# A change to a kernel

A Trainium2 kernel in raw Bass. Each change is traced through the code before it is run; then its result is given, and at the end why.

## The inputs

From the reference program:

~~~python
kernel_name = 'mk_gnn_preln_d2_gnn_r64_96c50f'
~~~

The reference program's inputs, by name, type and shape:

~~~text
x: float32 [50000, 128]
src: int32 [12500]
dst: int32 [12500]
edge_attr_128: float32 [12500, 128]
edge_weight1: float32 [12500, 1]
L0_gnn_W_in: float32 [128, 128]
L0_gnn_b_in: float32 [128]
L0_gnn_Wq: float32 [2, 128, 128]
L0_gnn_bq: float32 [2, 128]
L0_gnn_Wk: float32 [2, 128, 128]
L0_gnn_bk: float32 [2, 128]
L0_gnn_Wv: float32 [2, 128, 128]
L0_gnn_bv: float32 [2, 128]
L0_gnn_We: float32 [2, 1, 128]
L0_gnn_Wskip: float32 [2, 128, 128]
L0_gnn_bskip: float32 [2, 128]
L0_gnn_Wbeta: float32 [2, 384, 1]
L0_gnn_bn_gamma: float32 [2, 128]
L0_gnn_bn_beta: float32 [2, 128]
L1_gnn_u: float32 [64, 128]
L1_gnn_W1a: float32 [256, 256]
L1_gnn_b1a: float32 [256]
L1_gnn_W1b: float32 [256, 128]
L1_gnn_b1b: float32 [128]
L1_gnn_W2a: float32 [384, 256]
L1_gnn_b2a: float32 [256]
L1_gnn_W2b: float32 [256, 128]
L1_gnn_b2b: float32 [128]
~~~

## The kernel

This version passes the check below. Parts that the changes do not touch are left out, as marked.

~~~python
from collections import namedtuple
from contextlib import ExitStack, contextmanager
import concourse.bass as bass
from concourse import mybir
ALU = mybir.AluOpType
ACT = mybir.ActivationFunctionType
F32 = mybir.dt.float32
I32 = mybir.dt.int32
NODES, EDGES, D, HEADS, LAYERS = 50000, 12500, 128, 4, 2
HD = D // HEADS
TILE, TILES = 125, 4
CH = TILE * TILES
NCHUNK, ECHUNK = NODES // CH, EDGES // CH
# ... lines 14 to 21 left out
def made(k):
    return k + AHEAD + 1
def pipeline(eng, n, unroll, stages, peel=0):
    head = max(lag for lag, _ in stages) + peel
    turns = (n - head) // unroll
    def peeled(t):
        for lag, stage in stages:
            if 0 <= t - lag < n:
                stage(t - lag, (t - lag) % unroll, (t - lag) // unroll)
    for t in range(head):
        peeled(t)
    with eng.Fori(0, turns) as i:
        for s in range(unroll):
            for lag, stage in stages:
                d = head + s - lag
                stage(unroll * i + d, d % unroll, i + d // unroll)
    for t in range(head + unroll * turns, n + head - peel):
        peeled(t)
# ... lines 40 to 80 left out
def prepare(nc, a, w, scratch):
    with phase(nc, "prep") as ph, nc.Block() as block:
        loaded, ones_made, pool_made = ph.count("loaded"), ph.count("ones_made"), ph.count("pool_made")
# ... lines 84 to 101 left out
        psg = ph.ps("gate")
# ... lines 103 to 125 left out
                    load(t[:], a["L0_gnn_" + name].rearrange("l f -> f l"))
                load(beta3[:], a["L0_gnn_Wbeta"].rearrange("l (t f) o -> f l (t o)", t=3))
                load(ucol[:], a["L1_gnn_u"][0:1].rearrange("o f -> f o"))
                load(b2a[:], a["L1_gnn_b2a"].rearrange("(h f) -> f h", h=2))
                load(w.b1a[:], a["L1_gnn_b1a"].rearrange("(h f) -> f h", h=2))
                load(w.b1b[:], a["L1_gnn_b1b"].rearrange("(f o) -> f o", o=1))
            load(dsti[:], a["dst"].rearrange("(c p j) -> p c j", p=TILE, j=TILES))
            sp.wait_ge(pool_made, 1)
            c_last = ECHUNK - 1
            head = a["dst"][1:1 + c_last * CH]
            load(nxt[:, 0:c_last], head.rearrange("(c p j) -> p c j", p=TILE, j=TILES))
            tail = a["dst"][1 + c_last * CH:1 + c_last * CH + (TILE - 1) * TILES]
            load(nxt[0:TILE - 1, c_last], tail.rearrange("(p j) -> p j", j=TILES))
            load(nxt[TILE - 1:TILE, c_last, 0:TILES - 1], a["dst"][EDGES - TILES + 1:EDGES].rearrange("(o j) -> o j", o=1))
            sp.wait_ge(pool_made, 2)
            sp.dma_start(scratch.dst_pad[:, 0:1], minus1[:, 0:1]).then_inc(written, 16)
            sp.dma_start(scratch.dst_pad[:, EDGES + 1:EDGES + 2], minus1[:, 1:2]).then_inc(written, 16)
            sp.dma_start(scratch.dst_pad[:, 1:EDGES + 1], a["dst"].rearrange("(o e) -> o e", o=1)).then_inc(written, 16)
            sp.wait_ge(pool_made, 4)
            sp.dma_start(scratch.node_map.rearrange("(p n) w -> p (n w)", p=TILE), ident_map[:].rearrange("p n w -> p (n w)")).then_inc(written, 16)
            for c in range(ECHUNK):
                sp.dma_start(scratch.edge_row[c * CH:(c + 1) * CH].rearrange("(p j) w -> p (j w)", j=TILES),
                             edge_rows[:, c].rearrange("p j w -> p (j w)")).then_inc(written, 16)
            sp.wait_ge(dve_made, 99)
            sp.dma_start(scratch.end_index.rearrange("(c p j) -> p c j", p=TILE, j=TILES), endi[:]).then_inc(written, 16)
            sp.wait_ge(written, 16 * (5 + ECHUNK))
        all_loaded = 16 * len(n_loads)
        @block.gpsimd
        def _(pool):
            pool.memset(nxt[:], -1).then_inc(pool_made, 1)
            pool.memset(minus1[:], -1).then_inc(pool_made, 1)
            pool.iota(ident_map[:], [[1, NODES // TILE], [0, MAPW]], base=0, channel_multiplier=NODES // TILE).then_inc(pool_made, 1)
            pool.iota(edge_rows[:], [[CH, ECHUNK], [1, TILES], [0, MAPW]], base=NODES, channel_multiplier=TILES).then_inc(pool_made, 1)
            pool.memset(ones[:], 1.0).then_inc(ones_made, 1)
            pool.memset(w.ident[:], 0.0).then_inc(ones_made, 1)
# ... lines 161 to 167 stand in the diff
        def _(dve):
            n = 0
            def after(ins):
                nonlocal n
                n += 1
# ... lines 173 to 179 stand in the diff
                after(dve.tensor_tensor(gate_cols[:, l, 0:1], beta3[:, l, 0:1], beta3[:, l, 2:3], ALU.add))
                after(dve.tensor_tensor(gate_cols[:, l, 1:2], beta3[:, l, 1:2], beta3[:, l, 2:3], ALU.subtract))
                after(dve.tensor_scalar(w.gate_out[:, l], ones[:], gate_cols[:, l, 0:1], None, ALU.mult))
                after(dve.tensor_scalar(gate_x[:, l], ones[:], gate_cols[:, l, 1:2], None, ALU.mult))
            dve.wait_ge(pe_made, 1)
            after(dve.tensor_copy(wskipT[:].rearrange("p l f -> p (l f)"), ps[:, 0:LAYERS * D]))
            dve.wait_ge(pe_made, 2)
            after(dve.tensor_copy(w.gate_h[:].rearrange("p l f -> p (l f)"), psg[:, 0:LAYERS * D]))
            after(dve.tensor_copy(w.gate_b[:], psg[:, LAYERS * D:LAYERS * D + LAYERS]))
            after(dve.tensor_scalar(w.gate_bh[:], w.gate_b[:], 0.5, None, ALU.mult))
            after(dve.tensor_tensor(w.b2u[:], psg[:, 300:302], b2a[:], ALU.add))
            d, e = dsti[:].rearrange("p c j -> p (c j)"), nxt[:].rearrange("p c j -> p (c j)")
            after(dve.tensor_tensor(f1[:], d, e, ALU.not_equal))
            after(dve.scalar_tensor_tensor(out=f2[:], in0=d, scalar=float(-NOWHERE), in1=f1[:], op0=ALU.add, op1=ALU.mult))
            after(dve.tensor_scalar(endi[:].rearrange("p c j -> p (c j)"), f2[:], float(NOWHERE), None, ALU.add))
            dve.sem_inc(dve_made, 99 - n)
        @block.tensor
        def _(pe):
            pe.wait_ge(loaded, all_loaded)
            pe.wait_ge(ones_made, 6)
            for l in range(LAYERS):
                last = pe.transpose(ps[:, l * D:(l + 1) * D], w.Wskip[:, l], w.ident[:])
            last.then_inc(pe_made, 1)
            pe.wait_ge(dve_made, 4 * LAYERS + 1)
            for l in range(LAYERS):
                pe.matmul(psg[:, l * D:(l + 1) * D], wskipT[:, l], gate_x[:, l], start=True, stop=True)
                pe.matmul(psg[:, LAYERS * D + l:LAYERS * D + l + 1], gate_x[:, l], w.bskip[:, l:l + 1], start=True, stop=True)
            for h in range(2):
                last = pe.matmul(psg[:, 300 + h:301 + h], w2u[:, h * 128:(h + 1) * 128], ucol[:], start=True, stop=True)
            last.then_inc(pe_made, 1)
def norm_stats(dve, x, st, stats_made):
    for j in range(x.shape[1]):
        last = dve.bn_stats(st[:, j], x[:, j])
    last.then_inc(stats_made, 1)
def norm_aggr(dve, st, mv, stats_seen, aggr_made):
    dve.sem_inc(stats_seen, 1)
    for j in range(st.shape[1]):
        last = dve.bn_aggr(mv[:, j], st[:, j])
    last.then_inc(aggr_made, 1)
def norm_bias(dve, nb, mv, rstd, sem):
    dve.scalar_tensor_tensor(out=nb, in0=mv[:, :, 0], scalar=-1.0, in1=rstd, op0=ALU.mult, op1=ALU.mult).then_inc(sem, 1)
def norm_relu(act, xn, x, rstd, nb, sem):
    for j in range(x.shape[1]):
        last = act.activation(xn[:, j], x[:, j], ACT.Relu, bias=nb[:, j:j + 1], scale=rstd[:, j:j + 1])
    last.then_inc(sem, 1)
def to_T(pe, ps, rows, ident, sem):
    for j in range(TILES):
        last = pe.transpose(ps[:, j * TILE:(j + 1) * TILE], rows[:, j], ident[0:TILE, 0:TILE])
    last.then_inc(sem, 1)
def to_rows(pe, ps, t, ident, ordered, sem):
    for j in range(TILES):
        last = pe.transpose(ps[0:TILE, j * D:(j + 1) * D], tile_cols(t, j, ordered), ident[:])
    last.then_inc(sem, 1)
def dense_first(nc, a, w, scratch):
    U = 4
    with phase(nc, "first") as ph:
        x = ph.sb("x", [TILE, U, TILES, D])
        xn = ph.sb("xn", [TILE, 2, TILES, D])
# ... lines 238 to 252 left out
        names = "stats seen aggr eps rstd nb xn xT h0 w_in h1 xz sig y ystats".split()
        m = Group(**{n: ph.stage(n + "_made") for n in names})
        with nc.Block() as block:
# ... lines 256 to 272 left out
            def _(dve):
# ... lines 274 to 281 left out
                def bias(k, q, r):
# ... lines 283 to 285 left out
                def make_h1(k, q, r):
                    dve.wait_ge(m.w_in, made(k))
                    dve.wait_ge(m.xz, made(k - U))
                    dve.wait_ge(h1_stored[q], 16 * r + 16)
                    dve.tensor_scalar(h1[:, q], psW[q % 2][:, 0:CH], w.b_in[:, 0:1], 0.0, ALU.add, ALU.max).then_inc(m.h1, 1)
                def make_y(k, q, r):
                    dve.wait_ge(m.sig, made(k))
                    dve.wait_ge(m.ystats, made(k - U))
                    dve.wait_ge(y_stored[q], 16 * r + 16)
                    dve.scalar_tensor_tensor(out=y[:, q], in0=psX[q % 2][:, 0:CH], scalar=w.bskip[:, 0:1],
                                             in1=sig[:, q % 2], op0=ALU.add, op1=ALU.mult).then_inc(m.y, 1)
                def ystats(k, q, r):
                    dve.wait_ge(m.y, made(k))
                    dve.bn_stats(w.ystats[:, bass.ds(k * 6, 6)], y[:, q]).then_inc(m.ystats, 1)
                pipeline(dve, NCHUNK, U, [(1, bias), (0, stats), (4, make_h1), (0, aggr), (6, make_y), (7, ystats)])
            @block.gpsimd
            def _(pool):
                def make_rstd(k, q, r):
                    pool.wait_ge(m.aggr, made(k))
                    pool.wait_ge(m.xn, made(k - 2))
                    pool.tensor_tensor(ve[:, q % 2], mv[:, q % 2, :, 1], w.eps[0:TILE, 0:TILES], ALU.add).then_inc(m.eps, 1)
                    pool.wait_ge(m.eps, made(k))
                    pool.tensor_tensor(rstd[:, q % 2], ve[:, q % 2], w.power[0:TILE, 0:TILES], ALU.pow).then_inc(m.rstd, 1)
                pipeline(pool, NCHUNK, U, [(0, make_rstd)])
            @block.tensor
            def _(pe):
# ... lines 312 to 319 left out
                def skip(k, q, r):
# ... lines 321 to 323 left out
                    pe.matmul(psX[q % 2][:, 0:CH], w.Wskip[:, 0], h1[:, q], start=True, stop=True).then_inc(m.xz, 1)
                pipeline(pe, NCHUNK, U, [(0, turn), (1, first), (3, skip)])
            @block.scalar
            def _(act):
# ... lines 328 to 331 left out
                def make_h0(k, q, r):
                    act.wait_ge(m.xT, made(k))
                    act.wait_ge(m.w_in, made(k - 2))
                    act.activation(h0[:, q % 2], psT[q % 2][:, 0:CH], ACT.Identity).then_inc(m.h0, 1)
                def make_sig(k, q, r):
                    act.wait_ge(m.xz, made(k))
                    act.wait_ge(m.y, made(k - 2))
                    act.activation(sig[:, q % 2], psZ[q % 2][:, 0:CH], ACT.Sigmoid, bias=w.gate_b[:, 0:1]).then_inc(m.sig, 1)
                pipeline(act, NCHUNK, U, [(0, make_xn), (1, make_h0), (4, make_sig)])
def batch_norm_params(nc, w, l):
    with phase(nc, f"bn{l}") as ph, nc.Block() as block:
# ... lines 343 to 349 left out
        def _(dve):
# ... lines 351 to 356 left out
            after(dve.bn_aggr(agg[:, 0], w.ystats[:]))
            after(dve.bn_aggr(agg[:, 1], w.wends[:]))
            after(dve.bn_aggr(agg[:, 2], w.ends[:]))
            after(dve.tensor_tensor(sq[:], agg[:, :, 0], agg[:, :, 0], ALU.mult))
            after(dve.tensor_tensor(sq[:], sq[:], agg[:, :, 1], ALU.add))
            after(dve.tensor_tensor(tmp[:, 0:1], agg[:, 1, 0:1], agg[:, 2, 0:1], ALU.subtract))
            after(dve.scalar_tensor_tensor(out=tmp[:, 1:2], in0=tmp[:, 0:1], scalar=ratio, in1=agg[:, 0, 0:1], op0=ALU.mult, op1=ALU.add))
            after(dve.tensor_tensor(tmp[:, 2:3], sq[:, 2:3], sq[:, 1:2], ALU.subtract))
            after(dve.scalar_tensor_tensor(out=tmp[:, 3:4], in0=tmp[:, 2:3], scalar=ratio, in1=sq[:, 0:1], op0=ALU.mult, op1=ALU.add))
            after(dve.tensor_tensor(tmp[:, 4:5], tmp[:, 1:2], tmp[:, 1:2], ALU.mult))
# ... lines 367 to 369 left out
            after(dve.tensor_tensor(w.bn[:, 0:1], w.gamma[:, l:l + 1], rs[:, 1:2], ALU.mult))
            after(dve.tensor_tensor(tmp[:, 6:7], tmp[:, 1:2], w.bn[:, 0:1], ALU.mult))
            after(dve.tensor_tensor(w.bn[:, 1:2], w.beta[:, l:l + 1], tmp[:, 6:7], ALU.subtract))
        @block.gpsimd
        def _(pool):
            pool.wait_ge(done, 12)
            pool.tensor_tensor(rs[:, 1:2], rs[:, 0:1], w.power[:, 0:1], ALU.pow).then_inc(pool_done, 1)
def dense_second(nc, a, w, scratch):
    U = 4
    with phase(nc, "second") as ph:
# ... lines 380 to 392 left out
        m = Group(**{n: ph.stage(n + "_made") for n in "bn h2 turned rows xz sig y ystats".split()})
        with nc.Block() as block:
# ... lines 395 to 418 left out
            def _(act):
                def bn(k, q, r):
                    act.wait_ge(y_loaded[q], 16 * r + 16)
                    act.wait_ge(m.h2, made(k - 2))
                    act.activation(act1[:, q % 2], yin[:, q], ACT.Relu, bias=w.bn[:, 1:2], scale=w.bn[:, 0:1]).then_inc(m.bn, 1)
# ... lines 424 to 428 left out
                def make_sig(k, q, r):
                    act.wait_ge(m.xz, made(k))
                    act.wait_ge(m.y, made(k - 2))
                    act.activation(sig[:, q % 2], psZ[q % 2][:, 0:CH], ACT.Sigmoid, bias=w.gate_b[:, 1:2]).then_inc(m.sig, 1)
                pipeline(act, NCHUNK, U, [(0, bn), (2, make_rows), (2, make_sig)])
            @block.vector
            def _(dve):
                def make_h2(k, q, r):
# ... lines 437 to 439 left out
                    dve.wait_ge(m.xz, made(k - U))
                    dve.tensor_tensor(h2[:, q], act1[:, q % 2], hin[:, q], ALU.add).then_inc(m.h2, 1)
                def make_y(k, q, r):
                    dve.wait_ge(m.sig, made(k))
                    dve.wait_ge(m.ystats, made(k - U))
                    dve.wait_ge(y_stored[q], 16 * r + 16)
                    dve.scalar_tensor_tensor(out=y[:, q], in0=psX[q % 2][:, 0:CH], scalar=w.bskip[:, 1:2],
                                             in1=sig[:, q % 2], op0=ALU.add, op1=ALU.mult).then_inc(m.y, 1)
                def ystats(k, q, r):
                    dve.wait_ge(m.y, made(k))
                    dve.bn_stats(w.ystats[:, bass.ds(k * 6, 6)], y[:, q]).then_inc(m.ystats, 1)
                pipeline(dve, NCHUNK, U, [(0, make_h2), (3, make_y), (4, ystats)])
            @block.tensor
            def _(pe):
# ... lines 454 to 457 left out
                def skip(k, q, r):
                    pe.wait_ge(m.y, made(k - 2))
                    pe.matmul(psZ[q % 2][:, 0:CH], w.gate_h[:, 1], h2[:, q], start=True, stop=True)
                    pe.matmul(psX[q % 2][:, 0:CH], w.Wskip[:, 1], h2[:, q], start=True, stop=True).then_inc(m.xz, 1)
                pipeline(pe, NCHUNK, U, [(0, turn), (0, skip)])
def dense_last(nc, a, w, scratch, out):
    U = 8
    with phase(nc, "last") as ph:
# ... lines 466 to 487 left out
        names = "bn h3 turned x1 x1b stats seen aggr eps rstd nb xn xT g hidden hid0 hid1 o_ps o"
        m = Group(**{n: ph.stage(n + "_made") for n in names.split()})
        with nc.Block() as block:
# ... lines 491 to 520 left out
            def _(act):
                def bn(k, q, r):
# ... lines 523 to 525 left out
                    act.activation(act1[:, q % 2], yin[:, q4], ACT.Relu, bias=w.bn[:, 1:2], scale=w.bn[:, 0:1]).then_inc(m.bn, 1)
# ... lines 527 to 530 left out
                def make_g(k, q, r):
                    act.wait_ge(m.xT, made(k))
                    act.wait_ge(m.hidden, made(k - 2))
                    act.activation(g[:, q % 2], psT[:, 0:CH], ACT.Identity).then_inc(m.g, 1)
                def make_hid0(k, q, r):
                    act.wait_ge(m.hidden, made(k))
                    act.wait_ge(m.o_ps, made(k - 2))
                    act.activation(hid[:, q % 2, 0], psH[q % 2][0][:, 0:CH], ACT.Relu, bias=w.b2u[:, 0:1]).then_inc(m.hid0, 1)
                pipeline(act, NCHUNK, U, [(3, make_xn), (0, bn), (4, make_g), (6, make_hid0)])
            @block.gpsimd
            def _(pool):
                def make_rstd(k, q, r):
                    pool.wait_ge(m.aggr, made(k))
                    pool.wait_ge(m.xn, made(k - 2))
                    pool.tensor_tensor(ve[:, q % 2], mv[:, q % 2, :, 1], w.eps[0:TILE, 0:TILES], ALU.add).then_inc(m.eps, 1)
                    pool.wait_ge(m.eps, made(k))
                    pool.tensor_tensor(rstd[:, q % 2], ve[:, q % 2], w.power[0:TILE, 0:TILES], ALU.pow).then_inc(m.rstd, 1)
# ... lines 548 to 553 left out
            def _(dve):
# ... lines 555 to 576 left out
                def bias(k, q, r):
# ... lines 578 to 591 left out
                pipeline(dve, NCHUNK, U, [(3, bias), (0, make_h3), (2, make_x1), (8, make_o), (2, stats), (6, make_hid1), (2, aggr)])
# ... lines 593 to 635 left out
def edge_first(nc, a, w, scratch):
    U = 4
    N2 = 2 * TILES
    with phase(nc, "efirst") as ph:
# ... lines 640 to 651 left out
        cont = ph.sb("cont", [128, 2, CH])
# ... lines 653 to 665 left out
        names = "stats aggr_seen aggr eps rstd nb xn xT h0 w_in h1d h1s xz sig yw cont begun cnt rcnt ywn ywstats init"
        m = Group(**{n: ph.stage(n + "_made") for n in names.split()})
        per = 16 * 3 * TILES
        with nc.Block() as block:
# ... lines 670 to 703 left out
            def _(pool):
# ... lines 705 to 711 left out
                def make_rstd(k, q, r):
                    pool.wait_ge(m.aggr, made(k))
                    pool.wait_ge(m.xn, made(k - U))
                    pool.tensor_tensor(ve[:, q], mv[:, q, :, 1], w.eps[0:TILE, 0:N2], ALU.add).then_inc(m.eps, 1)
                    pool.wait_ge(m.eps, made(k))
                    pool.tensor_tensor(rstd[:, q], ve[:, q], w.power[0:TILE, 0:N2], ALU.pow).then_inc(m.rstd, 1)
                pipeline(pool, ECHUNK, U, [(0, fetch), (1, make_rstd)])
            @block.vector
            def _(dve):
                dve.memset(ones[:], 1.0)
                dve.memset(cnt[:, U - 1, CH - 1:CH], 0.0).then_inc(m.init, 1)
                dve.wait_ge(m.init, made(0))
# ... lines 724 to 731 left out
                def bias(k, q, r):
# ... lines 733 to 735 left out
                def make_h1(k, q, r):
                    dve.wait_ge(m.w_in, made(k))
                    dve.wait_ge(m.xz, made(k - U))
# ... lines 739 to 742 left out
                def make_cont(k, q, r):
                    dve.wait_ge(win_loaded[q], 16 * r + 16)
                    dve.wait_ge(m.ywn, made(k - 2))
                    dve.tensor_tensor(cont[:, q % 2], win[:, q, 2:CH + 2], win[:, q, 1:CH + 1], ALU.is_equal).then_inc(m.cont, 1)
                def count(k, q, r):
# ... lines 748 to 750 left out
                    dve.tensor_tensor_scan(cnt[:, q], begun[:], ones[:], cnt[:, (q - 1) % U, CH - 1:CH], ALU.mult, ALU.add).then_inc(m.cnt, 1)
# ... lines 752 to 754 left out
                def make_yw(k, q, r):
                    dve.wait_ge(m.sig, made(k))
                    dve.wait_ge(yw_stored[q], 16 * r + 16)
                    dve.scalar_tensor_tensor(out=yw[:, q], in0=psX[:, 0:CH], scalar=w.bskip[:, 0:1],
                                             in1=sig[:], op0=ALU.add, op1=ALU.mult).then_inc(m.yw, 1)
                    dve.wait_ge(m.yw, made(k))
                    dve.wait_ge(m.cont, made(k))
                    dve.wait_ge(m.ywstats, made(k - 1))
                    dve.scalar_tensor_tensor(out=ywn[:], in0=cont[:, q % 2], scalar=-1.0, in1=yw[:, q], op0=ALU.add, op1=ALU.mult).then_inc(m.ywn, 1)
                    dve.wait_ge(m.ywn, made(k))
                    dve.bn_stats(w.wends[:, bass.ds(k * 6, 6)], ywn[:]).then_inc(m.ywstats, 1)
                pipeline(dve, ECHUNK, U, [(1, bias), (0, stats), (0, aggr), (1, make_h1), (1, make_cont), (1, count), (1, make_yw)])
            @block.tensor
            def _(pe):
# ... lines 769 to 780 left out
                def skip(k, q, r):
# ... lines 782 to 784 left out
                    pe.matmul(psX[:, 0:CH], w.Wskip[:, 0], h1[:, q, 0], start=True, stop=True).then_inc(m.xz, 1)
                pipeline(pe, ECHUNK, U, [(0, turn), (0, first), (0, skip)])
            @block.scalar
            def _(act):
# ... lines 789 to 792 left out
                def make_h0(k, q, r):
                    act.wait_ge(m.xT, made(k))
                    act.wait_ge(m.w_in, made(k - 2))
                    act.activation(by_edge(h0[:, q % 2, 0]), by_tile(psT[0]), ACT.Identity)
                    act.activation(by_edge(h0[:, q % 2, 1]), by_tile(psT[1]), ACT.Identity).then_inc(m.h0, 1)
                def make_sig(k, q, r):
                    act.wait_ge(m.xz, made(k))
                    act.wait_ge(m.yw, made(k - 1))
                    act.activation(sig[:], psZ[:, 0:CH], ACT.Sigmoid, bias=w.gate_b[:, 0:1]).then_inc(m.sig, 1)
                pipeline(act, ECHUNK, U, [(0, make_xn), (0, make_h0), (0, make_sig)])
def map_sources(nc, a, scratch):
    U = 4
# ... lines 805 to 812 left out
        with nc.Block() as block:
            @block.sync
            def _(sp):
                ph.start(sp)
                def load(k, q, r):
                    hold(sp, ph.seen, taken, made(k - U))
                    sp.dma_start(si[:, q], index_slot(a["src"], k * CH)).then_inc(idx_loaded[q], 16)
                def store(k, q, r):
                    hold(sp, ph.seen, taken, made(k))
                    sp.dma_start(index_slot(scratch.src_row, k * CH), sr[:, q]).then_inc(stored[q], 16)
                pipeline(sp, ECHUNK, U, [(0, load), (2, store)])
                for q in range(U):
                    sp.wait_ge(stored[q], 16 + 16 * len(range(q, ECHUNK, U)))
            @block.gpsimd
            def _(pool):
                def fetch(k, q, r):
                    pool.wait_ge(idx_loaded[q], 16 * r + 16)
                    pool.wait_ge(taken, made(k - U))
                    gather(pool, ph.seen, rows[:, q], scratch.node_map, si[:, q], moved[q])
                pipeline(pool, ECHUNK, U, [(0, fetch)])
            @block.vector
            def _(dve):
                def take(k, q, r):
                    dve.wait_ge(moved[q], per * r + per)
                    dve.wait_ge(stored[q], 16 * r + 16)
                    dve.tensor_copy(sr[:, q], rows[:, q, :, 0]).then_inc(taken, 1)
                pipeline(dve, ECHUNK, U, [(0, take)])
def attention(nc, a, w, scratch, l):
    U = 4
    with phase(nc, f"att{l}") as ph:
        hd, hs = ph.sb("hd", [128, U, CH]), ph.sb("hs", [128, U, CH])
        ew = ph.sb("ew", [1, U, CH])
        win = ph.sb("win", [128, U, CH + 2], I32)
        qs, prod = ph.sb("qs", [128, 2, CH]), ph.sb("prod", [128, 2, CH])
        cont, apart = ph.sb("cont", [128, U, CH + 1]), ph.sb("apart", [128, 2, CH])
# ... lines 848 to 862 stand in the diff
            def _(sp):
                ph.start(sp)
                def load(k, q, r):
                    hold(sp, ph.seen, m.gated, made(k - U))
                    sp.dma_start(hd[:, q], cols_of(scratch.hdT, k * CH)).then_inc(in_loaded[q], 16)
                    sp.dma_start(hs[:, q], cols_of(scratch.hsT, k * CH)).then_inc(in_loaded[q], 16)
                    sp.dma_start(ew[:, q], a["edge_weight1"][bass.ds(k * CH, CH), :].rearrange("e o -> o e")).then_inc(in_loaded[q], 16)
                    hold(sp, ph.seen, m.cont, made(k - U))
                    sp.dma_start(win[:, q], edge_window(scratch, k * CH)).then_inc(in_loaded[q], 16)
                def store(k, q, r):
                    hold(sp, ph.seen, m.yn, made(k))
                    sp.dma_start(cols_of(scratch.ydT, k * CH), yn[:, q]).then_inc(yn_stored[q], 16)
                pipeline(sp, ECHUNK, U, [(0, load), (5, store)])
                for q in range(U):
                    sp.wait_ge(yn_stored[q], 16 + 16 * len(range(q, ECHUNK, U)))
            @block.tensor
            def _(pe):
                def qkv(k, q, r):
                    pe.wait_ge(in_loaded[q], 64 * r + 64)
                    pe.wait_ge(m.qs, made(k - 1))
                    pe.wait_ge(m.prod, made(k - 1))
                    pe.wait_ge(m.pv, made(k - 2))
                    pe.matmul(psQ[:, 0:CH], w.Wq[:, l], hd[:, q], start=True, stop=True)
                    pe.matmul(psK[:, 0:CH], w.Wk[:, l], hs[:, q], start=True, stop=False)
                    pe.matmul(psK[:, 0:CH], w.We[:, l], ew[:, q], start=False, stop=True)
                    pe.matmul(psV[q % 2][:, 0:CH], w.Wv[:, l], hs[:, q], start=True, stop=False)
                    pe.matmul(psV[q % 2][:, 0:CH], w.We[:, l], ew[:, q], start=False, stop=True).then_inc(m.qkv, 1)
                def score(k, q, r):
                    pe.wait_ge(m.prod, made(k))
                    pe.wait_ge(m.ex, made(k - 1))
                    pe.matmul(psA[:, 0:CH], w.heads[:], prod[:, q % 2], start=True, stop=True).then_inc(m.score, 1)
                def skip(k, q, r):
                    pe.wait_ge(m.dx, made(k - 1))
                    pe.wait_ge(m.th, made(k - 1))
                    pe.matmul(psX[:, 0:CH], w.Wskip[:, l], hd[:, q], start=True, stop=True)
                    pe.matmul(psZ[:, 0:CH], w.gate_h[:, l], hd[:, q], start=True, stop=False).then_inc(m.xz, 1)
# ... lines 899 to 919 stand in the diff
                    act.wait_ge(m.qkv, made(k))
                    act.wait_ge(m.prod, made(k - 2))
                    act.activation(qs[:, q % 2], psQ[:, 0:CH], ACT.Identity, bias=w.bq[:, l:l + 1]).then_inc(m.qs, 1)
                def exps(k, q, r):
                    act.wait_ge(m.ex, made(k))
                    act.wait_ge(m.num, made(k - 2))
                    act.activation(ee[:, q % 2].rearrange("p a e -> p (a e)"), ex[:, q % 2].rearrange("p a e -> p (a e)"), ACT.Exp).then_inc(m.ee, 1)
                def gate(k, q, r):
# ... lines 928 to 934 stand in the diff
                dve.memset(den[:, 1, CH - 1:CH], 0.0)
                dve.memset(num[:, 1, CH - 1:CH], 0.0).then_inc(m.init, 1)
                dve.wait_ge(m.init, made(0))
                def product(k, q, r):
                    s, p = q % 2, 1 - q % 2
                    dve.wait_ge(in_loaded[q], 64 * r + 64)
                    dve.tensor_tensor(cont[:, q], win[:, q, 1:CH + 2], win[:, q, 0:CH + 1], ALU.is_equal).then_inc(m.cont, 1)
                    dve.wait_ge(m.mx, made(k - 1))
                    dve.tensor_copy(mx[:, s, 0:1], mx[:, p, CH:CH + 1]).then_inc(m.mx0, 1)
                    dve.wait_ge(m.cont, made(k))
                    dve.tensor_scalar(apart[:, s], cont[:, q, 0:CH], -1.0, BIG, ALU.add, ALU.mult).then_inc(m.apart, 1)
                    dve.wait_ge(m.qs, made(k))
                    dve.wait_ge(m.score, made(k - 2))
                    dve.scalar_tensor_tensor(out=prod[:, s], in0=psK[:, 0:CH], scalar=w.bk[:, l:l + 1], in1=qs[:, s],
                                             op0=ALU.add, op1=ALU.mult).then_inc(m.prod, 1)
                def maximum(k, q, r):
                    s = q % 2
                    dve.wait_ge(m.score, made(k))
                    dve.wait_ge(m.apart, made(k))
                    dve.wait_ge(m.mx0, made(k))
                    dve.tensor_tensor_scan(mx[:, s, 1:CH + 1], apart[:, s], psA[:, 0:CH], mx[:, s, 0:1], ALU.add, ALU.max).then_inc(m.mx, 1)
                    dve.wait_ge(m.mx, made(k))
                    dve.wait_ge(m.ee, made(k - 2))
                    dve.tensor_tensor(ex[:, s, 1], psA[:, 0:CH], mx[:, s, 1:CH + 1], ALU.subtract)
                    dve.tensor_tensor(ex[:, s, 0], mx[:, s, 0:CH], mx[:, s, 1:CH + 1], ALU.subtract).then_inc(m.ex, 1)
                def sums(k, q, r):
                    s, p = q % 2, 1 - q % 2
                    dve.wait_ge(m.ee, made(k))
                    dve.scalar_tensor_tensor(out=keep[:, s], in0=ee[:, s, 0], scalar=1.0, in1=cont[:, q, 0:CH],
                                             op0=ALU.min, op1=ALU.mult).then_inc(m.keep, 1)
                    dve.scalar_tensor_tensor(out=pv[:, s], in0=psV[s][:, 0:CH], scalar=w.bv[:, l:l + 1], in1=ee[:, s, 1],
# ... lines 966 to 975 stand in the diff
                    dve.wait_ge(m.xz, made(k))
                    dve.wait_ge(m.o, made(k))
                    dve.scalar_tensor_tensor(out=dx[:, s], in0=psX[:, 0:CH], scalar=w.bskip[:, l:l + 1], in1=o[:, s],
                                             op0=ALU.add, op1=ALU.subtract).then_inc(m.dx, 1)
                    dve.wait_ge(m.th, made(k))
                    dve.wait_ge(m.dx, made(k))
                    dve.scalar_tensor_tensor(out=gx[:, s], in0=th[:, s], scalar=1.0, in1=dx[:, s], op0=ALU.add, op1=ALU.mult).then_inc(m.gx, 1)
                    dve.wait_ge(m.gx, made(k))
                    dve.scalar_tensor_tensor(out=y[:, s], in0=gx[:, s], scalar=0.5, in1=o[:, s], op0=ALU.mult, op1=ALU.add).then_inc(m.y, 1)
                    dve.wait_ge(m.y, made(k))
                    dve.wait_ge(yn_stored[q], 16 * r + 16)
                    dve.wait_ge(m.ystats, made(k - U))
# ... lines 988 to 994 stand in the diff
        yn, hd, yw = (ph.sb(n, [128, U, CH]) for n in ("yn", "hd", "yw"))
        xd = ph.sb("xd", [TILE, U, TILES, D])
        win = ph.sb("win", [128, U, CH + 2], I32)
        cont = ph.sb("cont", [128, U, CH])
        yb, act1, hn = (ph.sb(n, [128, U, CH]) for n in ("yb", "act1", "hn"))
        actw, hw, sig, yw2, ywn = (ph.sb(n, [128, U, CH]) for n in ("actw", "hw", "sig", "yw2", "ywn"))
        rows = ph.sb("rows", [TILE, U, TILES, D])
        psR = [ph.ps(f"psR{s}") for s in range(U)]
        psX = [ph.ps(f"psX{s}") for s in range(U)]
        psZ = [ph.ps(f"psZ{s}") for s in range(U)]
        in_loaded = ph.loaded("in_loaded", U)
        hn_stored, rows_stored = ph.stored("hn_stored", U), ph.stored("rows_stored", U)
        names = "cont yb bn hn turned rows bnw hw xz sig yw2 ywn ywstats init"
        m = Group(**{n: ph.stage(n + "_made") for n in names.split()})
        table = scratch.h2 if l == 0 else scratch.x1
        last_of_slot = m.ywstats if l == 0 else m.rows
        col = lambda k: (ECHUNK - 1) * CH - k * CH
        with nc.Block() as block:
            @block.sync
            def _(sp):
                ph.start(sp)
                def load(k, q, r):
                    hold(sp, ph.seen, last_of_slot, made(k - U))
                    hold(sp, ph.seen, m.hn, made(k - U))
                    sp.dma_start(yn[:, q], cols_of(scratch.ydT, col(k))).then_inc(in_loaded[q], 16)
                    sp.dma_start(hd[:, q], cols_of(scratch.hdT, col(k))).then_inc(in_loaded[q], 16)
                    sp.dma_start(win[:, q], edge_window(scratch, col(k))).then_inc(in_loaded[q], 16)
                    if l == 0:
                        sp.dma_start(yw[:, q], cols_of(scratch.ywT, col(k))).then_inc(in_loaded[q], 16)
                    else:
                        sp.dma_start(flat(xd, q), rows_of(scratch.xd, col(k))).then_inc(in_loaded[q], 16)
                def store(k, q, r):
                    hold(sp, ph.seen, m.hn, made(k))
                    sp.dma_start(cols_of(scratch.hdT, col(k)), hn[:, q]).then_inc(hn_stored[q], 16)
                    hold(sp, ph.seen, m.rows, made(k))
# ... lines 1030 to 1035 left out
            def _(dve):
                dve.memset(yb[:, U - 1, 0:1], 0.0).then_inc(m.init, 1)
                dve.wait_ge(m.init, made(0))
                def spread(k, q, r):
                    dve.wait_ge(in_loaded[q], 64 * r + 64)
                    dve.tensor_tensor(cont[:, q], win[:, q, 2:CH + 2], win[:, q, 1:CH + 1], ALU.is_equal).then_inc(m.cont, 1)
                    dve.wait_ge(m.cont, made(k))
                    dve.wait_ge(m.yb, made(k - 1))
                    dve.wait_ge(m.bn, made(k - U))
                    dve.tensor_tensor_scan(yb[:, q, ::-1], cont[:, q, ::-1], yn[:, q, ::-1], yb[:, 1 - q, 0:1],
                                           ALU.mult, ALU.subtract).then_inc(m.yb, 1)
                def make_h(k, q, r):
# ... lines 1048 to 1051 left out
                    if l == 0:
                        dve.wait_ge(m.bnw, made(k))
                        dve.wait_ge(m.xz, made(k - U))
# ... lines 1055 to 1059 left out
                def make_y(k, q, r):
                    dve.wait_ge(m.sig, made(k))
                    dve.scalar_tensor_tensor(out=yw2[:, q], in0=psX[q][:, 0:CH], scalar=w.bskip[:, 1:2],
                                             in1=sig[:, q], op0=ALU.add, op1=ALU.mult).then_inc(m.yw2, 1)
                    dve.wait_ge(m.yw2, made(k))
                    dve.scalar_tensor_tensor(out=ywn[:, q], in0=cont[:, q], scalar=-1.0, in1=yw2[:, q], op0=ALU.add, op1=ALU.mult).then_inc(m.ywn, 1)
# ... lines 1066 to 1069 left out
            def _(act):
                def bn(k, q, r):
                    act.wait_ge(m.yb, made(k))
                    act.wait_ge(m.hn, made(k - U))
                    act.activation(act1[:, q], yb[:, q], ACT.Relu, bias=w.bn[:, 1:2], scale=w.bn[:, 0:1]).then_inc(m.bn, 1)
                    if l == 0:
                        act.wait_ge(m.hw, made(k - U))
                        act.activation(actw[:, q], yw[:, q], ACT.Relu, bias=w.bn[:, 1:2], scale=w.bn[:, 0:1]).then_inc(m.bnw, 1)
                        act.wait_ge(m.xz, made(k))
                        act.wait_ge(m.yw2, made(k - U))
                        act.activation(sig[:, q], psZ[q][:, 0:CH], ACT.Sigmoid, bias=w.gate_b[:, 1:2]).then_inc(m.sig, 1)
# ... lines 1081 to 1085 left out
            def _(pe):
                def turn(k, q, r):
# ... lines 1088 to 1090 left out
                    if l == 0:
# ... lines 1092 to 1094 left out
                        pe.matmul(psX[q][:, 0:CH], w.Wskip[:, 1], hw[:, q], start=True, stop=True).then_inc(m.xz, 1)
                pipeline(pe, ECHUNK, U, [(0, turn)])
def edge_sources(nc, a, w, scratch):
    U = 4
    with phase(nc, "esrc") as ph:
# ... lines 1100 to 1107 left out
        with nc.Block() as block:
# ... lines 1109 to 1135 left out
            def _(act):
                def copy(k, q, r):
                    act.wait_ge(m.xT, made(k))
                    act.wait_ge(stored[q], 16 * r + 16)
                    act.activation(by_edge(hs[:, q]), by_tile(psT[q % 2]), ACT.Identity).then_inc(m.hs, 1)
                pipeline(act, ECHUNK, U, [(0, copy)])
def edge_last(nc, a, w, scratch, out):
    U = 4
    N2 = 2 * TILES
    with phase(nc, "elast") as ph:
# ... lines 1146 to 1157 left out
        cont = ph.sb("cont", [128, U, CH])
# ... lines 1159 to 1169 left out
        names = ("ends xb stats aggr_seen aggr eps rstd nb xn xT g eaT eT cont hid0 hid1 hidden psm msg tot mean "
                 "hidden2 hid20 hid21 o_ps o init")
        m = Group(**{n: ph.stage(n + "_made") for n in names.split()})
        per = 16 * TILES
        with nc.Block() as block:
# ... lines 1175 to 1191 left out
            def _(pool):
# ... lines 1193 to 1196 left out
                def make_rstd(k, q, r):
# ... lines 1198 to 1200 left out
                    pool.tensor_tensor(ve[:, s], mv[:, s, :, 1], w.eps[0:TILE, 0:N2], ALU.add).then_inc(m.eps, 1)
                    pool.wait_ge(m.eps, made(k))
                    pool.tensor_tensor(rstd[:, s], ve[:, s], w.power[0:TILE, 0:N2], ALU.pow).then_inc(m.rstd, 1)
# ... lines 1204 to 1219 left out
            def _(dve):
                dve.memset(tot[:, 1, CH - 1:CH], 0.0).then_inc(m.init, 1)
                dve.wait_ge(m.init, made(0))
# ... lines 1223 to 1227 left out
                def count(k, q, r):
                    dve.wait_ge(in_loaded[q], 48 * r + 48)
                    dve.tensor_tensor(cont[:, q], win[:, q, 1:CH + 1], win[:, q, 0:CH], ALU.is_equal).then_inc(m.cont, 1)
# ... lines 1231 to 1233 left out
                def bias(k, q, r):
# ... lines 1235 to 1241 left out
                def total(k, q, r):
# ... lines 1243 to 1245 left out
                    dve.tensor_tensor_scan(tot[:, s], cont[:, q], msg[:, s], tot[:, 1 - s, CH - 1:CH], ALU.mult, ALU.add).then_inc(m.tot, 1)
                    dve.wait_ge(m.tot, made(k))
                    dve.wait_ge(m.hidden2, made(k - 2))
                    dve.tensor_tensor(mean[:, s], tot[:, s], rcnt[:, q], ALU.mult).then_inc(m.mean, 1)
# ... lines 1250 to 1259 left out
                pipeline(dve, ECHUNK, U, [(1, bias), (2, half), (3, half2), (0, stats), (2, total), (0, count), (3, output)], peel=U)
# ... lines 1261 to 1308 left out
            def _(act):
# ... lines 1310 to 1313 left out
                def make_g(k, q, r):
                    act.wait_ge(m.xT, made(k))
                    act.wait_ge(m.hidden2, made(k - 2))
                    act.activation(by_edge(g[:, q % 2, 0]), by_tile(psT[0]), ACT.Identity)
                    act.activation(by_edge(g[:, q % 2, 1]), by_tile(psT[1]), ACT.Identity).then_inc(m.g, 1)
                def make_msg(k, q, r):
                    act.wait_ge(m.psm, made(k))
                    act.wait_ge(m.tot, made(k - 2))
                    act.activation(msg[:, q % 2], psM[:, 0:CH], ACT.Identity, bias=w.b1b[:, 0:1]).then_inc(m.msg, 1)
                def make_eT(k, q, r):
                    act.wait_ge(m.eaT, made(k))
                    act.wait_ge(m.hidden, made(k - 1))
                    act.activation(by_edge(eT[:]), by_tile(psT[0]), ACT.Identity).then_inc(m.eT, 1)
                def half(k, q, r):
                    act.wait_ge(m.hidden, made(k))
                    act.wait_ge(m.psm, made(k - 2))
                    act.activation(hid[:, q % 2, 0], psH[0][:, 0:CH], ACT.Relu, bias=w.b1a[:, 0:1]).then_inc(m.hid0, 1)
                def half2(k, q, r):
                    act.wait_ge(m.hidden2, made(k))
                    act.wait_ge(m.o_ps, made(k - 2))
                    act.activation(hid2[:, q % 2, 0], psG[0][:, 0:CH], ACT.Relu, bias=w.b2u[:, 0:1]).then_inc(m.hid20, 1)
                pipeline(act, ECHUNK, U, [(0, make_xn), (0, make_g), (1, make_msg), (0, make_eT), (0, half), (1, half2)])
def program(nc, a, out):
    dram = lambda n, s, d=F32: nc.dram_tensor(n, s, d, kind="Internal").ap()
    scratch = Group(
        dst_pad=dram("dst_pad", (1, EDGES + 2), I32), end_index=dram("end_index", (EDGES,), I32),
        node_map=dram("node_map", (NODES, MAPW), I32), edge_row=dram("edge_row", (EDGES, MAPW), I32),
        src_row=dram("src_row", (EDGES,), I32),
        hT=dram("hT", (128, NODES)), yT=dram("yT", (128, NODES)),
        h2=dram("h2_rows", (NODES + EDGES, D)), x1=dram("x1_rows", (NODES + EDGES, D)),
        xd=dram("xd_rows", (EDGES, D)), x1d=dram("x1d_rows", (EDGES, D)),
        hdT=dram("hdT", (128, EDGES)), hsT=dram("hsT", (128, EDGES)), ydT=dram("ydT", (128, EDGES)),
        ywT=dram("ywT", (128, EDGES)), rcntT=dram("rcntT", (128, EDGES)))
    with ExitStack() as ctx:
        sb = lambda n, s, d=F32: ctx.enter_context(nc.sbuf_tensor(n, s, d))
        L = LAYERS
        w = Group(
            W_in=sb("W_in", [128, D]), Wq=sb("Wq", [128, L, D]), Wk=sb("Wk", [128, L, D]), Wv=sb("Wv", [128, L, D]),
            Wskip=sb("Wskip", [128, L, D]), We=sb("We", [1, L, D]), gate_h=sb("gate_h", [128, L, D]),
            gate_out=sb("gate_out", [128, L, D]), heads=sb("heads", [128, D]), ident=sb("ident", [128, 128]),
            W1a=sb("W1a", [128, 2, 256]), W1b=sb("W1b", [128, 2, D]), W2a=sb("W2a", [128, 2, 256]),
            W2b=sb("W2b", [128, 2, D]), b_in=sb("b_in", [128, 1]), bq=sb("bq", [128, L]), bk=sb("bk", [128, L]),
# ... lines 1356 to 1362 stand in the diff
        edge_first(nc, a, w, scratch)
        map_sources(nc, a, scratch)
        attention(nc, a, w, scratch, 0)
        dense_first(nc, a, w, scratch)
        batch_norm_params(nc, w, 0)
        edge_update(nc, a, w, scratch, 0)
        dense_second(nc, a, w, scratch)
        edge_sources(nc, a, w, scratch)
        attention(nc, a, w, scratch, 1)
        batch_norm_params(nc, w, 1)
        edge_update(nc, a, w, scratch, 1)
        dense_last(nc, a, w, scratch, out)
        edge_last(nc, a, w, scratch, out)
_INS = ['x', 'src', 'dst', 'edge_attr_128', 'edge_weight1', 'L0_gnn_W_in', 'L0_gnn_b_in', 'L0_gnn_Wq', 'L0_gnn_bq',
        'L0_gnn_Wk', 'L0_gnn_bk', 'L0_gnn_Wv', 'L0_gnn_bv', 'L0_gnn_We', 'L0_gnn_Wskip', 'L0_gnn_bskip',
        'L0_gnn_Wbeta', 'L0_gnn_bn_gamma', 'L0_gnn_bn_beta', 'L1_gnn_u', 'L1_gnn_W1a', 'L1_gnn_b1a', 'L1_gnn_W1b',
        'L1_gnn_b1b', 'L1_gnn_W2a', 'L1_gnn_b2a', 'L1_gnn_W2b', 'L1_gnn_b2b']
def kernel(**inputs):
    import numpy as _np
    import concourse.bacc as _bacc
    from concourse import mybir as _mybir
    from concourse.bass_utils import run_bass_kernel_spmd as _run
    nc = _bacc.Bacc("TRN2", target_bir_lowering=False, num_devices=1)
    arrays, args = {}, {}
    for name in _INS:
        v = _np.ascontiguousarray(inputs[name])
        arrays[f"in_{name}"] = v
        args[name] = nc.dram_tensor(f"in_{name}", v.shape, _mybir.dt.from_np(v.dtype), kind="ExternalInput").ap()
    out = nc.dram_tensor("out", (NODES, D), F32, kind="ExternalOutput").ap()
    program(nc, args, out)
    return _run(nc, [arrays], core_ids=[0]).results[0]["out"]
~~~

## The check

Each version is built for the chip and then run in the instruction-level simulator with its race detector on. The run must end, and the outputs must be finite and agree with the reference within bounds. A version can fail by a data race, a semaphore race, a deadlock, NaN or inf, wrong values, a read of memory that it has not written, or a refusal by the build. The simulator fills memory that was never written with NaN and refuses most reads of bytes that still belong to an earlier tile.

## Change 1, to the kernel above

~~~diff
--- before.py
+++ after.py
@@ -161,7 +161,8 @@
             pool.memset(w.heads[:], 0.0).then_inc(ones_made, 1)
             pool.memset(w.power[:], -0.5).then_inc(ones_made, 1)
             pool.memset(w.eps[:], EPS).then_inc(ones_made, 1)
-            pool.wait_ge(ones_made, 5)
+            pool.memset(w.two[:], 2.0).then_inc(ones_made, 1)
+            pool.wait_ge(ones_made, 6)
             pool.affine_select(out=w.ident[:], in_=w.ident[:], compare_op=ALU.not_equal, fill=1.0, base=0,
                                pattern=[[-1, 128]], channel_multiplier=1).then_inc(ones_made, 1)
         @block.vector
@@ -173,7 +174,7 @@
                 ins.then_inc(dve_made, 1)
                 dve.wait_ge(dve_made, n)
             dve.wait_ge(loaded, all_loaded)
-            dve.wait_ge(ones_made, 6)
+            dve.wait_ge(ones_made, 7)
             for h in range(HEADS):
                 dve.memset(w.heads[h * HD:(h + 1) * HD, h * HD:(h + 1) * HD], float(HD) ** -0.5)
             for l in range(LAYERS):
@@ -848,15 +849,14 @@
         mx = ph.sb("mx", [128, 2, CH + 1])
         ex, ee = ph.sb("ex", [128, 2, 2, CH]), ph.sb("ee", [128, 2, 2, CH])
         keep, pv = ph.sb("keep", [128, 2, CH]), ph.sb("pv", [128, 2, CH])
-        inverse = ph.sb("inverse", [128, CH])
-        den, num, rden = (ph.sb(n, [128, 2, CH]) for n in ("den", "num", "rden"))
+        den, num, lden, rden, dr, left, o0 = (ph.sb(n, [128, 2, CH]) for n in ("den", "num", "lden", "rden", "dr", "left", "o0"))
         o, th, dx, gx, y = (ph.sb(n, [128, 2, CH]) for n in ("o", "th", "dx", "gx", "y"))
         yn = ph.sb("yn", [128, U, CH])
         psQ, psK, psA, psX, psZ = (ph.ps(n) for n in ("psQ", "psK", "psA", "psX", "psZ"))
         psV = [ph.ps(f"psV{s}") for s in range(2)]
         in_loaded = ph.loaded("in_loaded", U)
         yn_stored = ph.stored("yn_stored", U)
-        names = "qkv qs prod score cont apart mx0 mx ex ee keep pv den num inverse rden o xz gated th dx gx y yn ystats init"
+        names = "qkv qs prod score cont apart mx0 mx ex ee keep pv den num lden seed dr left o0 o xz gated th dx gx y yn ystats init"
         m = Group(**{n: ph.stage(n + "_made") for n in names.split()})
         with nc.Block() as block:
             @block.sync
@@ -899,21 +899,24 @@
                 def gate(k, q, r):
                     pe.wait_ge(m.o, made(k))
                     pe.matmul(psZ[:, 0:CH], w.gate_out[:, l], o[:, q % 2], start=False, stop=True).then_inc(m.gated, 1)
-                pipeline(pe, ECHUNK, U, [(1, score), (2, skip), (0, qkv), (2, gate)])
+                pipeline(pe, ECHUNK, U, [(1, score), (3, skip), (0, qkv), (3, gate)])
             @block.gpsimd
             def _(pool):
+                def overshoot(k, q, r):
+                    s = q % 2
+                    pool.wait_ge(m.seed, made(k))
+                    pool.wait_ge(m.left, made(k - 2))
+                    pool.tensor_tensor(dr[:, s], den[:, s], rden[:, s], ALU.mult).then_inc(m.dr, 1)
+                    pool.wait_ge(m.gated, made(k - 2))
+                    pool.wait_ge(m.y, made(k - 2))
+                    pool.wait_ge(m.num, made(k))
+                    pool.tensor_tensor(o0[:, s], num[:, s], rden[:, s], ALU.mult).then_inc(m.o0, 1)
                 def divide(k, q, r):
                     s = q % 2
-                    pool.wait_ge(m.den, made(k))
-                    pool.wait_ge(m.num, made(k))
-                    pool.wait_ge(m.gated, made(k - 2))
-                    pool.wait_ge(m.y, made(k - 2))
-                    pool.tensor_tensor(rden[:, s], den[:, s], inverse[:], ALU.pow).then_inc(m.rden, 1)
-                    pool.wait_ge(m.rden, made(k))
-                    pool.tensor_tensor(o[:, s], num[:, s], rden[:, s], ALU.mult).then_inc(m.o, 1)
-                pool.memset(inverse[:], -1.0).then_inc(m.inverse, 1)
-                pool.wait_ge(m.inverse, made(0))
-                pipeline(pool, ECHUNK, U, [(0, divide)])
+                    pool.wait_ge(m.left, made(k))
+                    pool.wait_ge(m.o0, made(k))
+                    pool.tensor_tensor(o[:, s], o0[:, s], left[:, s], ALU.mult).then_inc(m.o, 1)
+                pipeline(pool, ECHUNK, U, [(0, overshoot), (0, divide)])
             @block.scalar
             def _(act):
                 def query(k, q, r):
@@ -928,7 +931,19 @@
                     act.wait_ge(m.gated, made(k))
                     act.wait_ge(m.gx, made(k - 2))
                     act.activation(th[:, q % 2], psZ[:, 0:CH], ACT.Tanh, bias=w.gate_bh[:, l:l + 1], scale=0.5).then_inc(m.th, 1)
-                pipeline(act, ECHUNK, U, [(3, gate), (1, exps), (0, query)])
+                def guess(k, q, r):
+                    s = q % 2
+                    act.wait_ge(m.den, made(k))
+                    act.wait_ge(m.seed, made(k - 2))
+                    act.activation(lden[:, s], den[:, s], ACT.Ln).then_inc(m.lden, 1)
+                    act.wait_ge(m.lden, made(k))
+                    act.wait_ge(m.o0, made(k - 2))
+                    act.activation(rden[:, s], lden[:, s], ACT.Exp, scale=-1.0).then_inc(m.seed, 1)
+                def correct(k, q, r):
+                    act.wait_ge(m.dr, made(k))
+                    act.wait_ge(m.o, made(k - 2))
+                    act.activation(left[:, q % 2], dr[:, q % 2], ACT.Identity, bias=w.two[:], scale=-1.0).then_inc(m.left, 1)
+                pipeline(act, ECHUNK, U, [(2, guess), (1, exps), (0, query), (2, correct), (3, gate)])
             @block.vector
             def _(dve):
                 dve.memset(mx[:, 1, CH:CH + 1], 0.0)
@@ -966,10 +981,11 @@
                                              op0=ALU.add, op1=ALU.mult).then_inc(m.pv, 1)
                     dve.wait_ge(m.keep, made(k))
                     dve.wait_ge(m.den, made(k - 1))
-                    dve.wait_ge(m.o, made(k - 2))
+                    dve.wait_ge(m.dr, made(k - 2))
                     dve.tensor_tensor_scan(den[:, s], keep[:, s], ee[:, s, 1], den[:, p, CH - 1:CH], ALU.mult, ALU.add).then_inc(m.den, 1)
                     dve.wait_ge(m.pv, made(k))
                     dve.wait_ge(m.num, made(k - 1))
+                    dve.wait_ge(m.o0, made(k - 2))
                     dve.tensor_tensor_scan(num[:, s], keep[:, s], pv[:, s], num[:, p, CH - 1:CH], ALU.mult, ALU.add).then_inc(m.num, 1)
                 def combine(k, q, r):
                     s = q % 2
@@ -988,7 +1004,7 @@
                     dve.scalar_tensor_tensor(out=yn[:, q], in0=cont[:, q, 1:CH + 1], scalar=-1.0, in1=y[:, s], op0=ALU.add, op1=ALU.mult).then_inc(m.yn, 1)
                     dve.wait_ge(m.yn, made(k))
                     dve.bn_stats(w.ends[:, bass.ds(k * 6, 6)], yn[:, q]).then_inc(m.ystats, 1)
-                pipeline(dve, ECHUNK, U, [(0, product), (2, combine), (0, maximum), (1, sums)])
+                pipeline(dve, ECHUNK, U, [(0, product), (3, combine), (0, maximum), (1, sums)])
 def edge_update(nc, a, w, scratch, l):
     U = 2
     with phase(nc, f"upd{l}") as ph:
@@ -1356,7 +1372,7 @@
             bv=sb("bv", [128, L]), bskip=sb("bskip", [128, L]), gamma=sb("gamma", [128, L]), beta=sb("beta", [128, L]),
             gate_b=sb("gate_b", [128, L]), gate_bh=sb("gate_bh", [128, L]), b1a=sb("b1a", [128, 2]),
             b1b=sb("b1b", [128, 1]), b2u=sb("b2u", [128, 2]), b2b=sb("b2b", [TILE, D]),
-            power=sb("power", [128, 2 * TILES]), eps=sb("eps", [128, 2 * TILES]),
+            power=sb("power", [128, 2 * TILES]), eps=sb("eps", [128, 2 * TILES]), two=sb("two", [128, 1]),
             ystats=sb("ystats", [128, 6 * NCHUNK]), ends=sb("ends", [128, 6 * ECHUNK]), wends=sb("wends", [128, 6 * ECHUNK]),
             bn=sb("bn", [128, 2]))
         prepare(nc, a, w, scratch)
~~~

### Trace

**1. The hunks.**
- Hunk 1: Pool adds `memset(w.two)` with an increment of `ones_made`; its own wait goes from 5 to 6.
- Hunk 2: the DVE wait on `ones_made` goes from 6 to 7.
- Hunk 3: `inverse` is removed; SBUF tiles `lden, dr, left, o0` of [128, 2, CH] are added; stage semaphores `inverse, rden` become `lden, seed, dr, left, o0`.
- Hunk 4: PE lags of `skip` and `gate` go from 2 to 3; Pool `divide` is split into `overshoot` (writes `dr`, `o0`) and `divide` (writes `o`).
- Hunk 5: ACT gains `guess` (writes `lden`, `rden`) and `correct` (writes `left`), with a new stage order.
- Hunk 6: `sums` waits on `m.dr` instead of `m.o`, and adds a wait on `m.o0`.
- Hunk 7: the DVE lag of `combine` goes from 2 to 3.
- Hunk 8: `w.two` [128, 1] is allocated.

**2. Counting `ones_made` on Pool.** Before the change the increments were `ones`, `ident`, `heads`, `power`, `eps` (values 1 to 5), then `affine_select` (6). After it they are the same five, then `two` (6), then `affine_select` (7). Pool's `wait_ge(ones_made, 6)` covers all six memsets, including the `ident` zeroing that `affine_select` reads. DVE's `wait_ge(ones_made, 7)` covers all seven increments. Both edited waits agree with the new count.

**3. The third waiter.** The PE block of `prepare` is not in the diff and still reads:
`pe.wait_ge(loaded, all_loaded)`, `pe.wait_ge(ones_made, 6)`, then `pe.transpose(ps[:, l * D:(l + 1) * D], w.Wskip[:, l], w.ident[:])`.
In the passing version 6 was the increment of `affine_select(out=w.ident[:], ...)`. Now 6 is reached by the memset of `w.two`, before `affine_select` has started, since Pool itself waits for 6 before issuing it.

Does anything else order the `affine_select` write of `w.ident` before the transpose?
- `loaded` counts the SP loads. SP waits on `pool_made` at 1, 2 and 4, and those increments come from the memsets and iotas that precede the `ones_made` group. None of them follows `affine_select`.
- `pe.wait_ge(dve_made, 4 * LAYERS + 1)` would carry DVE's wait for 7, but it stands after both transposes.

So PE's read of `w.ident` and Pool's write of `w.ident` have no chain of waits between them. The Trainium skill's page "Trainium Architecture — The Big Picture" says the engines run independently, are ordered only through semaphores, and that unsynchronised access to the same memory is a real hazard. This is a data race in `prepare`, the first phase, and the edge is missing on every schedule.

Is it a semaphore race instead? All increments of `ones_made` come from Pool, and the seventh is issued only after Pool has seen 6. The value 6 therefore always means the six memsets, so the wait is unambiguous and only too low. The seventh increment may land before or after PE's wait, so a semaphore report is possible but secondary.

**4. First writers of the new names.** `w.two` is written in `prepare` and read in a later phase; the phase boundary lines are left out. `lden` and `rden` are written by `guess` before `overshoot` reads `rden` under `m.seed, made(k)`. `dr` is read under `m.dr, made(k)`, `left` under `m.left, made(k)`, and `o0` under `m.o0, made(k)`. All new operands are in SBUF, so Pool touches no PSUM. The bias `w.two[:]` is a [128, 1] pointer operand.

**5. Slot reuse, slot k % 2.**
- `lden`: the last reader is the Exp of k-2, covered by `m.seed, made(k - 2)`.
- `rden`: the readers are `dr` and `o0` of k-2. ACT waits `m.o0, made(k - 2)`. The `dr` instruction of k-2 precedes it on Pool, and `correct(k-2)` on ACT already waited `m.dr, made(k-2)` two turns earlier, which closes it.
- `dr`: the reader is `correct(k-2)`, covered by `m.left, made(k - 2)`.
- `o0`: the reader is `divide(k-2)`. Pool waits `m.gated, made(k - 2)`, and the gate matmul waited `m.o, made(k-2)`.
- `o`: the readers are the gate matmul and `combine` of k-2. The waits on `m.gated` and `m.y` stand in `overshoot(k)`, just ahead of `divide(k)` on the same queue.
- `left`: covered by `m.o, made(k - 2)`.
- `den`: the readers are Ln, `dr` and the next scan. `m.dr, made(k - 2)` follows `m.seed`, which follows Ln. Pool's read of `den(k)` is ordered through `m.seed`, `m.lden` and `m.den`.
- `num`: covered by `m.o0, made(k - 2)`.

No unguarded reuse appears in the attention phase.

**6. Deadlock check in attention.** Turn t runs, in order:
- PE: score(t-1), skip(t-3), qkv(t), gate(t-3).
- ACT: guess(t-2), exps(t-1), query(t), correct(t-2), gate(t-3).
- DVE: product(t), combine(t-3), maximum(t), sums(t-1).
- Pool: overshoot(k), divide(k).

First trips: PE qkv(0), ACT query(0) and DVE product(0) complete. DVE maximum(0) needs score(0), which is PE's first item of turn 1 and needs only `prod(0)`. PE qkv(1) follows, then ACT exps(0) and query(1), then DVE product(1). maximum(1) needs score(1) from PE turn 2, available after `prod(1)` and `ex(0)`. sums(0) writes `den(0)`. ACT turn 2 runs guess(0), exps(1) and query(2); qkv(2) needs `pv(0)` from sums(0), which is done. Pool writes `dr(0)` and `o0(0)`, correct(0) runs, and `o(0)` follows.

Middle, t = 10:
- DVE product(10) needs query(10), which stands behind guess(8). That needs `den(8)` from DVE turn 9 and `o0(6)`, both earlier.
- query(10) needs qkv(10), which stands behind score(9) and skip(7). Those need `ex(8)`, `dx(6)` and `th(6)`, all from turn 9 or before.
- combine(7) needs `xz(7)`, `o(7)` and `th(7)`. `o(7)` needs correct(7) from ACT turn 9.
- `th(7)` is ACT's last item of turn 10, behind correct(8), which needs `dr(8)`. Pool reaches `dr(8)` after divide(7), and that instruction precedes the waits on `gated(6)` and `y(6)`. It does not depend on combine(7).
- PE gate(7) needs only `o(7)`.

Tail: ECHUNK = 25 and head = 3 give turns = 22 // 4 = 5 and peeled turns 23 to 27, so every stage reaches k = 24. Pool has head 0, 6 turns and peeled turn 24. No cycle forms.

The slots of depth U = 4 still suffice at lag 3: `load(k)` waits `gated(k - 4)`, and qkv(t) needs load(t), which needs gate(t-4) from PE turn t-1. `cont[:, q]` is rewritten by product(t) after combine(t-4) in DVE turn t-1, which waits for its own `yn`.

**7. Values and space.** `den` is a sum of exponentials with the running maximum subtracted, so it is at least about 1 and Ln is finite. `o = num·r·(2 − den·r)` is one Newton step on r ≈ 1/den. SBUF grows by 4 × 4000 − 2000 = 14,000 bytes per partition. The printed attention tiles sum to about 32 KB at depth 4, 8 KB for `yn`, 8 KB more for the fifth depth-4 tile, and about 92 KB at depth 2, so roughly 135 KB plus about 15 KB of weights, well under 208 KiB. The semaphore count rises by 3 per attention phase; the allocation lines are left out.

**8. Weighing.** The attention rewrite closes on every access traced. The fault is step 3: PE's unchanged `wait_ge(ones_made, 6)` no longer covers `affine_select`, and it is met in the first phase, before any attention code. The forecast is a data race on `w.ident` between Pool's write and PE's transpose, with a semaphore report on `ones_made` as the lesser alternative.

Verdict before the run: it fails with a data race (chance of passing: 6 in 100).

### Result

The version failed with a data race.

~~~text
RaceCondition: Single-core race (core 0)
READ(ident) without proper synchronization with prior op WRITE(ident) which is Pool instruction #16, but this READ is only synchronized with Pool instructions through #15.
Prior Instruction I-132 :  PL TensorScalarAffineSelect out=[dt.float32@ident_set:[[128, 128], [1, 128]]] in=[R[Pool_val_1065353216_133], dt.float32@ident_set:[[128, 128], [1, 128]]] base=0 pattern=[[-1, 128]] channel_multiplier=1 compare_op=AluOpType.not_equal fill_value=nan  update:S[prep_ones_made]++1
Current Instruction I-182 :  PE Matmult wait:S[prep_ones_made]>=6 out=[dt.float32@prep_small_set:[[512, 128], [1, 128]]] in=[dt.float32@ident_set:[[128, 128], [1, 128]], dt.float32@Wskip_set:[[256, 128], [1, 128]]] start_tensor_calc=True stop_tensor_calc=True is_transpose=True tile_size=(128, 128) tile_position=(0, 0) 
~~~

## Trying a fix

Step 3 of the trace found this fault. Pool instruction #16 in the message is the `affine_select` that writes `ident`, I-132; PE's transpose, I-182, waits for `prep_ones_made` >= 6 and is therefore ordered only through #15, the new memset of `w.two`. The wait in the PE block has to be 7.

~~~diff
--- before.py
+++ after.py
@@ -198,5 +198,5 @@
         def _(pe):
             pe.wait_ge(loaded, all_loaded)
-            pe.wait_ge(ones_made, 6)
+            pe.wait_ge(ones_made, 7)
             for l in range(LAYERS):
                 last = pe.transpose(ps[:, l * D:(l + 1) * D], w.Wskip[:, l], w.ident[:])
~~~

The seventh increment of `ones_made` belongs to `affine_select`, so waiting for 7 orders the transpose after the write of `ident`. Seven increments exist and Pool needs nothing from PE, so the wait cannot block. No tile or semaphore is added. The remaining risk is the attention phase, which no run has reached yet: slot reuse, the lag of 3, the precision of Ln and Exp, and left-out lines. The trace found its accesses closed. Chance of passing: 77 in 100.

The patched version passed the check.

The run confirms that raising PE's wait to 7 cures the fault, and the rewritten attention phase passes; it was not run on a chip. The try's words that no run had reached the attention phase hold only for the rewritten form, since the kernel before the change passed the check with the old one. The wait adds only the order needed and gives up just the chance to transpose before `affine_select` ends. Pool, DVE and PE now all have the new count. No run tested the attention hunks alone.

## Why change 1 failed

The rule comes from the Trainium skill's page "Trainium Architecture — The Big Picture": engines are ordered only through semaphores. In the passing kernel five memsets came before `affine_select`, so the value 6 was its own increment and protected the transpose.

A chip is exposed too (not run): a transpose that starts before `affine_select` lands reads a zeroed or partial `w.ident`, and `wskipT` and `w.gate_h` derive from it; waiting for the loads may often hide this.

The trace in hindsight. Step 3 decided it. One false figure in step 7: "about 92 KB at depth 2"; the printed depth-2 tiles (`qs`, `prod`, `apart`, `mx`, `keep`, `pv`, seven from `den` to `o0`, five from `o` to `y`, with `ex` and `ee` double) give about 22 × 4,000 = 88 KB. Step 3 is also wrong that a semaphore report is possible, and step 8 repeats it as the lesser alternative. An increment that a `wait_ge` did not count is safe when it is ordered after the increments that the wait counted, and Pool issues the seventh only after it has seen 6. The patched version keeps the attention rewrite and passes, which agrees with the conclusions of steps 5 to 7 in the simulator. Steps 4 and 7 rested on left-out lines (phase boundary, semaphore allocation); the "about 15 KB of weights" was an estimate.

To carry over. When a change inserts an increment into a counting semaphore's sequence, list every `wait_ge` on that semaphore on every engine, including lines outside the diff, and recount which instruction each threshold now names.
